# A change to a kernel

A Trainium2 kernel in raw Bass. Each change is traced through the code before it is run; then its result is given, and at the end why.

## The inputs

From the reference program:

~~~python
kernel_name = 'mk_metaformer_d1_conv_nchw256_r2_0886f8'
~~~

The reference program's inputs, by name, type and shape:

~~~text
x: float32 [16, 128, 32, 32]
L0_conv_w_qkv: float32 [768, 128]
L0_conv_w_out: float32 [128, 256]
L0_conv_b_out: float32 [128]
L0_ffn_Wr: float32 [128, 8]
L0_ffn_br: float32 [8]
L0_ffn_W1: float32 [8, 128, 128]
L0_ffn_b1: float32 [8, 128]
L0_ffn_g1: float32 [8, 128]
L0_ffn_be1: float32 [8, 128]
L0_ffn_m1: float32 [8, 128]
L0_ffn_v1: float32 [8, 128]
L0_ffn_W2: float32 [8, 128, 128]
L0_ffn_b2: float32 [8, 128]
L0_ffn_g2: float32 [8, 128]
L0_ffn_be2: float32 [8, 128]
L0_ffn_m2: float32 [8, 128]
L0_ffn_v2: float32 [8, 128]
L0_ffn_Wo: float32 [8, 128, 128]
L0_ffn_bo: float32 [8, 128]
~~~

## The kernel

This version passes the check below. Parts that the changes do not touch are left out, as marked.

~~~python
from contextlib import ExitStack
import numpy as np
import concourse.bass as bass
from concourse import mybir
F32 = mybir.dt.float32
F32R = mybir.dt.float32r
ALU = mybir.AluOpType
ACT = mybir.ActivationFunctionType
AX = mybir.AxisListType
IMAGES, C, SIDE = 16, 128, 32
PIXELS = SIDE * SIDE
CHUNKS = PIXELS // 128
HEADS, HEAD_DIM = 8, 32
LATENT = HEADS * HEAD_DIM
EXPERTS, HIDDEN = 8, 128
BANK = 512
LN_C_EPS, LN_T_EPS, BN_EPS = 1e-6, 1e-5, 1e-3
G1, V1, B1, M1, BE1, G2, V2, B2, M2, BE2 = range(10)
S1, T1, S2 = range(3)
MINUS_HALF, BN_EPS_K, ONE_C, MINUS_ONE = range(4)
CONSTANTS = {MINUS_HALF: -0.5, BN_EPS_K: BN_EPS, ONE_C: 1.0 / C, MINUS_ONE: -1.0}
TWO_MEAN, DIFFERENCE, SQUARES, BETWEEN, MINUS_MEAN, WITHIN, VARIANCE = range(7)
SHIFT, RSTD = range(2)
# ... lines 24 to 29 left out
def metaformer_kernel(nc, x, w_qkv, w_out, b_out, Wr, br, W1, W2, Wo, small, bo, ident_in, heads_in, out):
    SLOTS = IMAGES * EXPERTS
    L3_LAG = 4
# ... lines 33 to 40 stand in the diff
    with ExitStack() as ctx:
        def sb(name, shape, dt=F32):
            return ctx.enter_context(nc.sbuf_tensor(name, shape, dt))
        def sem(name):
            return ctx.enter_context(nc.semaphore(name))
        psum = ctx.enter_context(nc.psum_tensor("psum", [128, 8, BANK], F32))
        def banks(first, n):
            return psum[:, first:first + n, :].rearrange("p b n -> p (b n)")
        w_hi = sb("w_hi", [128, 3, EXPERTS, 128], F32R)
        w_lo = sb("w_lo", [128, 3, EXPERTS, 128], F32R)
        ident = sb("ident", [128, 128])
        t2 = sb("t2", [HIDDEN, EXPERTS])
        minus_t2 = sb("minus_t2", [HIDDEN, EXPERTS])
        t2_diag = sb("t2_diag", [HIDDEN, EXPERTS, EXPERTS + 1])
        bo_sb = sb("bo_sb", [EXPERTS, C])
# ... lines 56 to 61 stand in the diff
            return route_all[:, n].rearrange("p (n c) -> p n c", n=CHUNKS)
        heads = sb("heads", [128, 128])
        wqkv_sb = sb("wqkv_sb", [128, 6, C])
        wout_sb = sb("wout_sb", [C, LATENT])
        bout_sb = sb("bout_sb", [C, 1])
        wkT_hi = sb("wkT_hi", [C, LATENT], F32R)
        wkT_lo = sb("wkT_lo", [C, LATENT], F32R)
# ... lines 69 to 73 left out
        minus_mean = sb("minus_mean", [128, 128])
        xT = sb("xT", [128, CHUNKS, C])
        x1T = sb("x1T", [128, CHUNKS, C])
# ... lines 77 to 80 left out
        x_res = [sb(f"x_res{p}", [C, PIXELS]) for p in range(2)]
# ... lines 82 to 94 left out
        xn2T = sb("xn2T", [128, CHUNKS, C])
# ... lines 96 to 100 left out
        norms = sb("norms", [128, 4, 2, 2, CHUNKS])
        p_tok, p_chan, p_k, p_e, p_g = banks(0, 2), banks(2, 2), banks(4, 2), banks(6, 1), banks(7, 1)
        k_out = [p_k, p_tok]
        p_late = banks(6, 2)
# ... lines 105 to 114 left out
        x1_stored = [sem(f"x1_stored{p}") for p in range(2)]
        rows_stored, rows_loaded = [sem(f"rows_stored{p}") for p in range(2)], sem("rows_loaded")
        rows_turned, rows_moved = sem("rows_turned"), sem("rows_moved")
        xs_scaled, xs_made = sem("xs_scaled"), sem("xs_made")
        const_set = sem("const_set")
        wT_done, wkT_done, wk_hi_done, wk_moved = sem("wT_done"), sem("wkT_done"), sem("wk_hi_done"), sem("wk_moved")
        mean_done, wk_centred, w_centred, wout_turned = sem("mean_done"), sem("wk_centred"), sem("w_centred"), sem("wout_turned")
        by_head_done, by_head_moved = sem("by_head_done"), sem("by_head_moved")
        bn_step, cols_done, bcast_done, scaled = sem("bn_step"), sem("cols_done"), sem("bcast_done"), sem("scaled")
# ... lines 124 to 130 stand in the diff
        g_moved, max_done, negmax_done = sem("g_moved"), sem("max_done"), sem("negmax_done")
        rsum_done, y_moved, stats1_done, m_lo_done = sem("rsum_done"), sem("y_moved"), sem("stats1_done"), sem("m_lo_done")
        x1_done, xn_lo_done, stats2_done, norm2_first = sem("x1_done"), sem("xn_lo_done"), sem("stats2_done"), sem("norm2_first")
# ... lines 134 to 140 stand in the diff
                return dict(s=t + 3 < IMAGES, n=t + 2 < IMAGES, a=t + 1 < IMAGES, c=t >= 1, f=t >= 2, d=t >= 3)
            for t in range(4):
                step(t, t, **valid(t))
# ... lines 144 to 149 left out
        def scalar_share(image):
            return 4 if isinstance(image, int) and image >= SHARED else 2
        def in_count(u, r):
# ... lines 153 to 159 stand in the diff
        grown = sb("grown", [128, CHUNKS, EXPERTS])
        total = sb("total", [128, CHUNKS])
        share = sb("share", [128, CHUNKS])
        route = sb("route", [128, EXPERTS, CHUNKS])
        routeT = sb("routeT", [32 + EXPERTS, BANK])
        route_rows = heads[0:EXPERTS * CHUNKS, :]
        bias_out = x1T[:].rearrange("p n c -> p (n c)")
        sb("spacer_experts", [128, 104])
        xs_in = [sb(f"xs_in{p}", [C, PIXELS]) for p in range(2)]
        xs_hi = [sb(f"xs_hi{p}", [C, PIXELS], F32R) for p in range(2)]
# ... lines 170 to 174 left out
        feat_most = sb("feat_most", [C, PIXELS])
# ... lines 176 to 179 left out
        x_tokens = [xT[:], as_tokens(4), xs_in[1][:].rearrange("p (n c) -> p n c", c=C), as_tokens(5)]
        x1_tokens = [x1T[:], w_raw[:, 2]]
        last_tokens, spare_norm = as_tokens(5), as_tokens(4)
        def rstd_rows(t):
            return xs_in[0][:] if isinstance(t, int) and t < 4 else w_raw[:, 0].rearrange("p e h -> p (e h)")
        by_head = feat_most[:].rearrange("p (j n) -> p j n", j=2)
        woutT = xs_in[0][:, 0:LATENT]
        z1, z2, y = [banks(4, 2), banks(6, 2)], banks(0, 2), banks(2, 2)
        xs_loaded = [sem(f"xs_loaded{p}") for p in range(2)]
        route_stored = sem("route_stored")
# ... lines 190 to 196 stand in the diff
        bias_done, bias_moved, feat_most_moved = sem("bias_done"), sem("bias_moved"), sem("feat_most_moved")
# ... lines 198 to 204 stand in the diff
        def slots(engine, slot, begin=BRIDGED):
            period = 2 * EXPERTS
            first = L3_LAG + EXPERTS
            for s in range(begin, first):
                slot(s, s, s // EXPERTS)
            trips = (SLOTS - first) // period - 1
            with engine.Fori(0, trips) as i:
                for k in range(first, first + period):
# ... lines 213 to 219 left out
        def _(sp):
# ... lines 221 to 240 left out
            def store_rows(index, q):
                sp.wait_ge(rows_moved, index + 1)
                sp.dma_start(rows_dram[index].rearrange("o (r c) -> (o r) c", c=128), rows_out[q][:]).then_inc(rows_stored[q], 16)
            def step(t, r, s, n, a, c, f, d):
# ... lines 245 to 267 left out
                if at(t, IMAGES - 1):
                    sp.wait_ge(rows_stored[1], stored_count(5, 1))
                    sp.wait_ge(x1_stored[1], 16)
                    sp.wait_ge(g_done, IMAGES - 1)
                    sp.dma_start(xs_in[1][:], x1_dram[1]).then_inc(xs_loaded[1], 16)
                if not isinstance(t, int) or t >= 2:
                    sp.wait_ge(x1t_done, t - 1)
                sp.dma_start(x_res[p][:], x[t]).then_inc(res_loaded[p], 16)
                if c:
                    sp.wait_ge(x1_done, t)
                    sp.dma_start(x1_dram[t - 1], x_res[q][:]).then_inc(x1_stored[q], 16)
                if at(t, 2):
                    sp.wait_ge(bo_full_done, 1)
                    sp.dma_start(bo_full[32:32 + EXPERTS], bo_full[0:EXPERTS]).then_inc(bo_copied, 16)
                if at(t, IMAGES - 2):
                    load_rows(1)
            rounds(sp, step)
            for index in range(IMAGES, IMAGES + 4):
                store_rows(index, index % 2)
                if index == IMAGES + 1:
                    sp.wait_ge(x1_done, IMAGES)
                    sp.dma_start(x1_dram[IMAGES - 1], x_res[1][:]).then_inc(x1_stored[1], 16)
            sp.wait_ge(routeT_moved, 1)
            sp.dma_start(route_dram.rearrange("e (n p) -> (e n) p", p=128), route_rows).then_inc(route_stored, 16)
            sp.wait_ge(route_stored, 16)
            for n in range(2):
                sp.dma_start(routeT[32 * n:32 * n + EXPERTS], route_dram[:, BANK * n:BANK * (n + 1)]).then_inc(routeT_loaded, 16)
            for e in (2, 4, 3, 5, 6, 7, 0, 1):
                sp.dma_start(route_all[:, e, :], route_dram[e:e + 1, :].to_broadcast([128, PIXELS])).then_inc(route_loaded[e], 16)
            for p in range(2):
                sp.wait_ge(x1_stored[p], 16 * (IMAGES // 2))
                sp.wait_ge(rows_stored[p], 16 * (IMAGES // 2 + 2))
                sp.wait_ge(x1t_done, IMAGES)
                sp.dma_start(x_res[p][:], x1_dram[p]).then_inc(x1_loaded[p], 16)
            def load(b, p):
                sp.wait_ge(xs_lo_done, b - 1)
                sp.wait_ge(xs_hi_done, b - 1)
                sp.dma_start(xs_in[p][:], x1_dram[b]).then_inc(xs_loaded[p], 16)
                load_rows(b)
                sp.wait_ge(out_done, b - 1)
                sp.dma_start(out[b - 2], x_res[p][:]).then_inc(out_stored[p], 16)
                sp.wait_ge(out_stored[p], 8 * b - 8 * p)
                sp.dma_start(x_res[p][:], x1_dram[b]).then_inc(x1_loaded[p], 16)
# ... lines 311 to 322 left out
        def _(pe):
# ... lines 324 to 381 left out
            def products_by_head():
                for j in range(2):
                    for h, bank in enumerate((p_tok[:, 0:BANK], p_tok[:, BANK:PIXELS], p_e, p_g)):
                        rows_of_head = slice(HEAD_DIM * h, HEAD_DIM * (h + 1))
                        mm = pe.matmul(bank[:, 128 * j:128 * (j + 1)], wqkv_sb[rows_of_head, 4 + j, :],
                                       woutT[rows_of_head, 128 * j:128 * (j + 1)], start=True, stop=True)
                mm.then_inc(by_head_done, 1)
            def heads_out():
                for j in range(2):
                    for h in range(4):
                        mm = pe.matmul(p_g[32 * h:32 * (h + 1), 128 * j:128 * (j + 1)],
# ... lines 393 to 395 left out
            def add_m(q):
                for n in range(2):
# ... lines 398 to 400 left out
                    mm = pe.matmul(p_chan[:, px], mT_lo[:], xn_hi[q][:, px], start=False, stop=True)
                mm.then_inc(mx_done, 1)
            def turn_rows(t, k, bank):
                pe.wait_ge(ln_done, t + 3)
                wait(pe, rows_moved, t + 1)
                if bank is p_e and not at(t, -1):
                    pe.wait_ge(e_moved, 4 * t + 4)
                pe.transpose(bank[0:3 * CHUNKS, 384:512],
                             norms[:, k].rearrange("p f k n -> p (f k n)")[:, CHUNKS:4 * CHUNKS], ident[:]).then_inc(rows_turned, 1)
# ... lines 410 to 412 left out
            def spread_scales(dst, col):
                for e in range(EXPERTS):
                    mm = pe.transpose(dst[:, 128 * e:128 * (e + 1)], cols[:, col, e:e + 1].to_broadcast([128, 128]), ident[:])
                mm.then_inc(bcast_done, 1)
            def shift_weights():
                pe.wait_ge(scaled, 1)
                pe.wait_ge(first_cols_done, 1)
                for e in range(EXPERTS):
                    pe.transpose(p_chan[:, 128 * e:128 * (e + 1)], cols[:, T1, e:e + 1].to_broadcast([128, 128]), ident[:])
                    mm = pe.matmul(p_chan[:, 128 * e:128 * (e + 1)], minus_mean[:], w_raw[:, 0, e, :], start=False, stop=True,
                                   skip_group_check=True)
                mm.then_inc(shift_done, 1)
# ... lines 425 to 430 stand in the diff
                mm.then_inc(wo_t2_done, 1)
            def turn(dst, chunk):
                return turn_part(dst, 128, chunk)
            def turn_part(dst, rows, chunk, first=0, last=CHUNKS):
                for n in range(first, last):
                    mm = pe.transpose(dst[0:rows, 128 * n:128 * (n + 1)], chunk(n), ident[:])
                return mm
            def k_half(t, p, j):
# ... lines 439 to 449 left out
                for n in range(2):
# ... lines 451 to 453 left out
                    for w, xs in ((wkT_hi, xn_hi), (wkT_lo, xn_hi), (wkT_hi, xn_lo)):
                        mm = pe.matmul(k_out[j][:, px], w[:, half], xs[p][:, px],
                                       start=w is wkT_hi and xs is xn_hi, stop=xs is xn_lo)
                    mm.then_inc(k_done, 1)
            def turn_e(t, i):
# ... lines 459 to 463 left out
                for n in range(2):
                    chunk = 2 * i + n
                    for j in range(2):
                        mm = pe.transpose(e_out[i][:, 256 * n + 128 * j:256 * n + 128 * (j + 1)],
                                          ek[j][:, 128 * chunk:128 * (chunk + 1)], ident[:])
                mm.then_inc(e_done, 1)
            def add_g(t, r, i):
# ... lines 471 to 473 left out
                for n in range(2):
                    chunk = 2 * i + n
                    mm = pe.matmul(p_g[:, 0:LATENT], x_tokens[r][:, chunk, :], ekT[:, chunk, :],
                                   start=chunk == 0, stop=chunk == CHUNKS - 1)
                if i == 3:
                    mm.then_inc(g_done, 1)
            def layer(dst, which, e, hi, lo, first, last):
                for w, part in ((w_hi, hi), (w_lo, hi), (w_hi, lo)):
                    for n in range(2):
                        px = slice(BANK * n, BANK * (n + 1))
# ... lines 484 to 489 stand in the diff
                    mm = pe.matmul(dst[:, px], w[:, 0, s, :], part[:, px], start=w is w_hi and part is xs_hi[0],
                                   stop=part is xs_lo[0], skip_group_check=True)
                return mm
            def half_layer2(n):
                px = slice(BANK * n, BANK * (n + 1))
                for w, part in ((w_hi, h1_hi[0]), (w_lo, h1_hi[0]), (w_hi, h1_lo[0])):
                    mm = pe.matmul(z2[:, px], w[:, 1, 0, :], part[:, px], start=w is w_hi and part is h1_hi[0],
                                   stop=part is h1_lo[0], skip_group_check=True)
                return mm
            def layer1_into(dst, s):
                layer(dst, 0, s, xs_hi[0], xs_lo[0], True, True).then_inc(l1_done, 1)
            def layer1(s, k, image):
                e, p = k % EXPERTS, k // EXPERTS
                if e == 0:
                    pe.wait_ge(xs_lo_done, image + 1)
                wait(pe, h1_lo_done, s - 1)
                layer(z1[k % 2], 0, e, xs_hi[p], xs_lo[p], True, True).then_inc(l1_done, 1)
            def layer2(s, k):
                pe.wait_ge(h1_lo_done, s + 1)
                if isinstance(s, int) and s <= EARLY:
                    wait(pe, z2_moved, s)
                elif at(s, EARLY + 1):
                    pe.wait_ge(h2w_done, EARLY)
                elif not at(s, SLOTS - 1):
                    pe.wait_ge(h2w_done, s)
                layer(z1[(k + 1) % 2] if at(s, SLOTS - 1) else z2, 1, k % EXPERTS, h1_hi[k % 2], h1_lo[k % 2],
                      True, True).then_inc(l2_done, 1)
            def layer3(s, k, image):
# ... lines 518 to 524 left out
                if isinstance(s, int) and s == SLOTS - 1 + L3_LAG:
                    for n in range(2):
                        px = slice(BANK * n, BANK * (n + 1))
                        pe.wait_ge(last_low_done, n + 1)
                        for w, part in ((w_hi, h2_hi), (w_lo, h2_hi), (w_hi, h2_lo)):
                            mm = pe.matmul(y[:, px], w[:, 2, e, :], part[r][:, px], start=False, stop=part is h2_lo,
# ... lines 531 to 543 left out
            for j in range(2):
                mm = pe.transpose(p_chan[:, BANK + 128 * j:BANK + 128 * (j + 1)],
# ... lines 546 to 550 left out
            for k in range(2):
                mm = pe.transpose(p_chan[:, 128 * k:128 * (k + 1)], wqkv_sb[:, 2 + k, :], ident[:])
# ... lines 553 to 568 left out
            pe.wait_ge(h1_lo_done, 1)
            half_layer1(p_k, 1, 0)
            pe.wait_ge(y_moved, IMAGES)
            for j in range(2):
                mm = pe.matmul(p_g[:, 256:384], wqkv_sb[:, j, :], y_sb[:, j, :], start=j == 0, stop=j == 1)
            mm.then_inc(m_done, 1)
            half_layer1(p_k, 1, 1).then_inc(l1_done, 1)
# ... lines 576 to 578 left out
            turn_rows(IMAGES, 0, p_g)
            half_layer2(0)
            half_layer2(1).then_inc(l2_done, 1)
# ... lines 582 to 633 stand in the diff
                if exists(s):
                    layer1(s, k, image)
                if exists(s - 1):
                    layer2(s - 1, k - 1)
                if exists(s - L3_LAG):
                    layer3(s, k, image)
            slots(pe, slot, BRIDGED + 1)
        @block.scalar
        def _(act):
# ... lines 643 to 712 left out
            def norm2_high(image, k, tokens, out):
                act.wait_ge(ln_done, image + 6)
                wait(act, feat_done, image if out is xn2T else 0)
                for n in range(scalar_share(image)):
                    ins = nc.scalar.activation(out[:, n, :], tokens[:, n, :], ACT.Identity,
                                               bias=norms[:, k, SHIFT, 1, n:n + 1], scale=norms[:, k, RSTD, 1, n:n + 1])
                ins.then_inc(norm2_first, 1)
# ... lines 720 to 724 left out
            def move_rows(index, q, bank):
                act.wait_ge(rows_turned, index + 1)
                if not isinstance(index, int) or index >= 2:
                    act.wait_ge(rows_stored[q], stored_count(index, q) - 16)
                nc.scalar.activation(rows_out[q][:], bank[0:3 * CHUNKS, 384:512], ACT.Identity,
                                     bias=row_bias[:, 0:1]).then_inc(rows_moved, 1)
            def first_xs_high(b):
                act.wait_ge(xs_made, b + 1)
                nc.scalar.copy(xs_hi[b][:], xs_in[b][:]).then_inc(xs_hi_done, 1)
            def move_e(t, r, i):
# ... lines 735 to 738 left out
                for n in range(2):
                    chunk = 2 * i + n
                    ins = nc.scalar.activation(ekT[:, chunk, :], e_out[i][:, LATENT * n:LATENT * (n + 1)], ACT.Identity,
                                               scale=norms[:, (r + 2) % 4, RSTD, 0, chunk:chunk + 1])
                ins.then_inc(e_moved, 1)
# ... lines 744 to 751 left out
            def h1_high(s, k, src=None):
                r = k % 2
                act.wait_ge(l1_done, s + 1)
                wait(act, l2_done, s - 1)
                nc.scalar.activation(h1_hi[r][:], z1[r] if src is None else src, ACT.Relu).then_inc(h1_hi_done, 1)
# ... lines 757 to 762 stand in the diff
                wait(act, l3_done, s - RING + 1)
                nc.scalar.copy(h2_hi[r][:], h2w[r]).then_inc(h2_hi_done, 1)
            act.wait_ge(x0_turned, 1)
            nc.scalar.copy(x_tokens[0][:, 0:4, :], p_k[:, 0:BANK].rearrange("p (n c) -> p n c", c=C)).then_inc(x0_copied, 1)
            act.wait_ge(tx_done, 1)
            nc.scalar.copy(x_tokens[0][:, 4:CHUNKS, :], p_k[:, BANK:PIXELS].rearrange("p (n c) -> p n c", c=C)).then_inc(copy1_done, 1)
            act.wait_ge(wT_done, 1)
            nc.scalar.copy(woutT, p_chan[:, BANK:BANK + LATENT]).then_inc(wout_turned, 1)
            act.wait_ge(wkT_done, 1)
            nc.scalar.copy(wkT_hi[:], p_chan[:, 0:LATENT]).then_inc(wk_hi_done, 1)
            copy_x(1, 1, p_late)
            act.wait_ge(x0_scaled, 1)
            nc.scalar.copy(xn_hi[0][:, 0:BANK], x_in[0][:, 0:BANK]).then_inc(xn0_hi_done, 1)
            act.wait_ge(x0_scaled, 2)
            nc.scalar.copy(xn_hi[0][:, BANK:PIXELS], x_in[0][:, BANK:PIXELS]).then_inc(xn_hi_done, 1)
# ... lines 778 to 782 left out
            nc.scalar.copy(gT[:], p_g[:, 0:LATENT]).then_inc(g_moved, 1)
            move_rows(IMAGES, 0, p_e)
            norm2_high(IMAGES - 3, 0, x1_tokens[1], spare_norm)
            act.wait_ge(m_done, IMAGES)
            act.wait_ge(mx_done, IMAGES - 1)
            nc.scalar.copy(mT_hi[:], p_g[:, 256:384]).then_inc(m_hi_done, 1)
            move_rows(IMAGES + 1, 1, p_g)
            h1_high(1, 1, p_k)
# ... lines 791 to 818 stand in the diff
            def slot(s, k, image):
                if exists(s) and not at(s, BRIDGED):
                    h1_high(s, k)
                if exists(s - 2):
                    h2_high(s - 2, k - 2)
                if k % EXPERTS == 4 and exists(s + EXPERTS):
                    p = 1 - k // EXPERTS
                    act.wait_ge(xs_made, image + 2)
                    wait(act, l1_done, s - 4)
                    nc.scalar.copy(xs_hi[p][:], xs_in[p][:]).then_inc(xs_hi_done, 1)
            slots(act, slot)
        @block.vector
        def _(dve):
            flat = [w_raw[:, k].rearrange("p e h -> p (e h)") for k in range(3)]
            def step(t, r, s, n, a, c, f, d):
# ... lines 834 to 837 left out
                if c:
# ... lines 839 to 843 left out
                    for j in range(2):
                        ins = nc.vector.tensor_scalar(y_sb[:, j, :], p_g[:, 128 * j:128 * (j + 1)], rsum[:, j:j + 1], None, ALU.mult)
# ... lines 846 to 851 stand in the diff
                    halves(0, x_tokens[2], 2)
                if at(t, 1):
# ... lines 854 to 856 left out
                if at(t, 0):
                    dve.wait_ge(shift_done, 1)
                    dve.wait_ge(scaled, 1)
                    nc.vector.tensor_tensor(flat[0], flat[0], p_chan, ALU.add).then_inc(w1_shifted, 1)
                if c:
                    dve.wait_ge(m_hi_done, t)
                    nc.vector.tensor_tensor(mT_lo[:], p_g[:, 256:384], mT_hi[:].bitcast(F32), ALU.subtract).then_inc(m_lo_done, 1)
# ... lines 864 to 887 left out
            def scale_expert_input(b):
                nc.vector.tensor_tensor(xs_in[b][:], xs_in[b][:], rows[:, PIXELS:], ALU.mult).then_inc(xs_scaled, 1)
            def shift_expert_input(b):
                dve.wait_ge(xs_scaled, b + 1)
                nc.vector.tensor_tensor(xs_in[b][:], xs_in[b][:], rows[:, 0:PIXELS], ALU.add).then_inc(xs_made, 1)
# ... lines 893 to 896 left out
            def centre(k, n, order):
                nc.vector.tensor_reduce(w_mean[:, k:k + n], wqkv_sb[:, k:k + n, :], AX.X, ALU.add).then_inc(mean_done, 1)
                dve.wait_ge(mean_done, 2 * order + 1)
                nc.vector.tensor_scalar(w_mean[:, k:k + n], w_mean[:, k:k + n], 1.0 / C, None, ALU.mult).then_inc(mean_done, 1)
                dve.wait_ge(mean_done, 2 * order + 2)
                return nc.vector.tensor_tensor(wqkv_sb[:, k:k + n, :], wqkv_sb[:, k:k + n, :],
                                               w_mean[:, k:k + n].unsqueeze(2).to_broadcast([128, n, C]), ALU.subtract)
            def scale_weights(k):
                dve.wait_ge(expert_w, 6 * 16)
                dve.wait_ge(bcast_done, k + 1)
                nc.vector.tensor_tensor(flat[k], flat[k], p_chan, ALU.mult).then_inc(scaled, 1)
            def halves(k, tokens, image):
                halves_part(k, tokens, image, 0, CHUNKS).then_inc(stats_done[k], 1)
            def halves_part(k, tokens, image, first, last):
                dve.wait_ge((copy1_done, copy2_done)[k], image + 1)
# ... lines 912 to 924 stand in the diff
                    dve.wait_ge(stats_done[0], t + 3)
                if ks.stop == 2:
                    dve.wait_ge(stats_done[1], t - 2)
                wait(dve, ln_done, t + 2)
                nc.vector.tensor_tensor(o[:, TWO_MEAN], h[:, :, :, 1], h[:, :, :, 4], ALU.add)
                nc.vector.tensor_tensor(o[:, DIFFERENCE], h[:, :, :, 1], h[:, :, :, 4], ALU.subtract)
                nc.vector.tensor_tensor(o[:, SQUARES], h[:, :, :, 2], h[:, :, :, 5], ALU.add).then_inc(sums_done, 1)
# ... lines 932 to 935 left out
                nc.vector.scalar_tensor_tensor(out=o[:, WITHIN], in0=o[:, SQUARES], scalar=1.0 / C, in1=eps[:, ks],
                                               op0=ALU.mult, op1=ALU.add).then_inc(terms_done, 1)
# ... lines 938 to 947 left out
            def h1_low(s, k, src=None):
                r = k % 2
                dve.wait_ge(h1_hi_done, s + 1)
                nc.vector.scalar_tensor_tensor(out=h1_lo[r][:], in0=z1[r] if src is None else src, scalar=0.0, in1=h1_hi[r][:].bitcast(F32),
                                               op0=ALU.max, op1=ALU.subtract).then_inc(h1_lo_done, 1)
            def weigh(s, k):
                e = k % EXPERTS
                z, weights = z2, route_all[:, e, :]
                if isinstance(s, int) and s < EARLY:
                    dve.wait_ge(z2_moved, s + 1)
                    z = z2_early[s]
                else:
                    dve.wait_ge(l2_done, s + 1)
                    if at(s, SLOTS - 1):
# ... lines 962 to 968 stand in the diff
                wait(dve, h2_lo_done, s - RING + 1)
                nc.vector.scalar_tensor_tensor(out=h2w[k % RING], in0=z, scalar=minus_t2[:, e:e + 1], in1=weights,
                                               op0=ALU.max, op1=ALU.mult).then_inc(h2w_done, 1)
            def finish(b, p):
                dve.wait_ge(l3_done, EXPERTS * (b + 1))
                dve.wait_ge(x1_biased, b + 1)
                nc.vector.tensor_tensor(x_res[p][:], y, x_res[p][:], ALU.add).then_inc(out_done, 1)
            dve.wait_ge(const_set, CONSTANTS_SET)
# ... lines 977 to 980 left out
            for n in range(4, CHUNKS):
                ins = nc.vector.bn_stats(st[:, 0, n, :], x_tokens[0][:, n, :])
# ... lines 983 to 1006 left out
            for j in range(2):
                ins = nc.vector.tensor_scalar(y_sb[:, j, :], p_g[:, 128 * j:128 * (j + 1)], rsum[:, j:j + 1], None, ALU.mult)
            ins.then_inc(y_moved, 1)
            statistics(IMAGES + 1, OF_X1)
            dve.wait_ge(m_hi_done, IMAGES)
            nc.vector.tensor_tensor(mT_lo[:], p_g[:, 256:384], mT_hi[:].bitcast(F32), ALU.subtract).then_inc(m_lo_done, 1)
            dve.wait_ge(mx_done, IMAGES)
            dve.wait_ge(res_loaded[1], 8 * IMAGES)
            nc.vector.scalar_tensor_tensor(out=x_res[1][:], in0=p_chan, scalar=bout_sb[:, 0:1], in1=x_res[1][:],
                                           op0=ALU.add, op1=ALU.add).then_inc(x1_done, 1)
# ... lines 1017 to 1040 stand in the diff
            nc.vector.tensor_tensor(shifted[:], logits[:], top[:].unsqueeze(2).to_broadcast([128, CHUNKS, EXPERTS]),
                                    ALU.subtract).then_inc(step_done, 1)
            dve.wait_ge(grown_done, 1)
            nc.vector.tensor_reduce(total[:], grown[:], AX.X, ALU.add).then_inc(step_done, 1)
            dve.wait_ge(step_done, 4)
            nc.vector.reciprocal(share[:], total[:]).then_inc(step_done, 1)
# ... lines 1047 to 1057 stand in the diff
                if k % EXPERTS == L3_LAG and exists(s - EXPERTS):
                    finish(image - 1, 1 - k // EXPERTS)
                if exists(s):
                    h1_low(s, k)
                if exists(s - 1):
                    weigh(s - 1, k - 1)
# ... lines 1064 to 1071 left out
            for n, px in enumerate(LAST_PIECES):
                dve.wait_ge(l3_done, SLOTS + (n > 0))
                nc.vector.tensor_tensor(x_res[1][:, px], y[:, px], x_res[1][:, px], ALU.add).then_inc(last_done, 1)
        @block.gpsimd
        def _(pool):
            nc.gpsimd.memset(minus_mean[:], -1.0 / 128).then_inc(const_set, 1)
# ... lines 1078 to 1083 stand in the diff
            nc.gpsimd.memset(eps[:, 0], LN_C_EPS).then_inc(const_set, 1)
            nc.gpsimd.memset(eps[:, 1], LN_T_EPS).then_inc(const_set, 1)
            pool.wait_ge(const_set, CONSTANTS_SET - 1)
            nc.gpsimd.memset(row_bias[0:CHUNKS], 1.0).then_inc(const_set, 1)
            steps = [0]
            def bn(ins):
                steps[0] += 1
                ins.then_inc(bn_step, 1)
# ... lines 1092 to 1113 left out
            def statistics(t, k, ks):
# ... lines 1115 to 1117 left out
                ins = nc.gpsimd.tensor_tensor(norms[:, k, RSTD, ks], terms[:, VARIANCE, ks],
# ... lines 1119 to 1126 left out
            def norm2(image, k, src, out, chunks):
                pool.wait_ge(ln_done, image + 6)
                wait(pool, feat_done, min(image, IMAGES - 2) if isinstance(image, int) else image)
                nc.gpsimd.tensor_tensor(ln_wait[:], const[:, ONE_C, 0:CHUNKS], const[:, ONE_C, 0:CHUNKS], ALU.add)
                for n in chunks:
                    ins = nc.gpsimd.tensor_scalar(out[:, n, :], src[:, n, :], norms[:, k, RSTD, 1, n:n + 1],
                                                  norms[:, k, SHIFT, 1, n:n + 1], ALU.mult, ALU.add)
                ins.then_inc(norm2_last, 1)
# ... lines 1135 to 1138 left out
            def scale_xs(b, p):
                pool.wait_ge(xs_loaded[p], 8 * b + (8 if p else 16))
                pool.wait_ge(rows_loaded, 16 * b + 16)
                nc.gpsimd.tensor_tensor(xs_in[p][:], xs_in[p][:], rows[:, PIXELS:], ALU.mult).then_inc(xs_scaled, 1)
            def shift_xs(b, p):
                pool.wait_ge(xs_scaled, b + 1)
                nc.gpsimd.tensor_tensor(xs_in[p][:], xs_in[p][:], rows[:, 0:PIXELS], ALU.add).then_inc(xs_made, 1)
# ... lines 1146 to 1149 left out
            def split_low(b, p):
                pool.wait_ge(xs_hi_done, b + 1)
                nc.gpsimd.tensor_tensor(xs_lo[p][:], xs_in[p][:], xs_hi[p][:].bitcast(F32), ALU.subtract).then_inc(xs_lo_done, 1)
# ... lines 1153 to 1177 left out
            def add_feature(image, normed):
                pool.wait_ge(norm2_first, image + 1)
                pool.wait_ge(norm2_last, image + 1)
                wait(pool, feat_done, image)
                nc.gpsimd.tensor_tensor(feat[:], feat[:], normed[:], ALU.add).then_inc(feat_done, 1)
# ... lines 1183 to 1186 left out
            def bias_x1(b, p):
                pool.wait_ge(x1_loaded[p], 8 * b + (8 if p else 16))
                nc.gpsimd.tensor_tensor(x_res[p][:], x_res[p][:], bias_out, ALU.add).then_inc(x1_biased, 1)
# ... lines 1190 to 1201 stand in the diff
            def slot(s, k, image):
                if exists(s - 2) and not at(s, SLOTS + 1):
                    h2_low(s - 2, k - 2)
                if k % EXPERTS == 1 and exists(s + EXPERTS):
                    scale_xs(image + 1, 1 - k // EXPERTS)
                if k % EXPERTS == 3 and exists(s + EXPERTS):
                    shift_xs(image + 1, 1 - k // EXPERTS)
                if k % EXPERTS == 5 and exists(s + EXPERTS):
                    split_low(image + 1, 1 - k // EXPERTS)
# ... lines 1211 to 1245 left out
~~~

## The check

Each version is built for the chip and then run in the instruction-level simulator with its race detector on. The run must end, and the outputs must be finite and agree with the reference within bounds. A version can fail by a data race, a semaphore race, a deadlock, NaN or inf, wrong values, a read of memory that it has not written, or a refusal by the build. The simulator fills memory that was never written with NaN and refuses most reads of bytes that still belong to an earlier tile.

## Change 1, to the kernel above

~~~diff
--- before.py
+++ after.py
@@ -33,8 +33,9 @@
     RING = 4
     BRIDGED = 6
     EARLY = 4
+    ROUTER_AT = 24
     LAST_PIECES = [slice(0, BANK), slice(BANK, BANK + 256), slice(BANK + 256, PIXELS)]
-    CONSTANTS_SET = 8 + len(CONSTANTS)
+    CONSTANTS_SET = 9 + len(CONSTANTS)
     x1_dram = nc.dram_tensor("x1_scratch", [IMAGES, C, PIXELS], F32, kind="Internal").ap()
     rows_dram = nc.dram_tensor("rows_scratch", [IMAGES + 4, 1, 3 * PIXELS], F32, kind="Internal").ap()
     route_dram = nc.dram_tensor("route_scratch", [EXPERTS, PIXELS], F32, kind="Internal").ap()
@@ -56,6 +57,9 @@
         bo_full = sb("bo_full", [32 + EXPERTS, C])
         wr_sb = sb("wr_sb", [C, EXPERTS])
         br_sb = sb("br_sb", [128, EXPERTS])
+        wr_part = sb("wr_part", [C, EXPERTS])
+        wr_wide = sb("wr_wide", [C, ROUTER_AT + 32])
+        terms_sum = sb("terms_sum", [128, 3, CHUNKS, EXPERTS])
         feat = sb("feat", [128, CHUNKS, C])
         route_all = sb("route_all", [128, EXPERTS, PIXELS])
         def as_tokens(n):
@@ -124,7 +128,7 @@
         shift_done, w1_shifted, w_hi_done, w_split = sem("shift_done"), sem("w1_shifted"), sem("w_hi_done"), sem("w_split")
         k_done, tx_done, y_done = sem("k_done"), sem("tx_done"), sem("y_done")
         m_done, mx_done, e_done, g_done = sem("m_done"), sem("mx_done"), sem("e_done"), sem("g_done")
-        x1t_done, last_turned = sem("x1t_done"), sem("last_turned")
+        x1t_done = sem("x1t_done")
         exp_done, m_hi_done = sem("exp_done"), sem("m_hi_done")
         e_moved, xn_hi_done = sem("e_moved"), sem("xn_hi_done")
         copy1_done, copy2_done = sem("copy1_done"), sem("copy2_done")
@@ -134,7 +138,6 @@
         stats_done = [stats1_done, stats2_done]
         sums_done, terms_done, var_done = sem("sums_done"), sem("terms_done"), sem("var_done")
         rstd_done, ln_done = sem("rstd_done"), sem("ln_done")
-        norm2_middle = sem("norm2_middle")
         norm2_last, feat_done = sem("norm2_last"), sem("feat_done")
         def rounds(engine, step):
             def valid(t):
@@ -153,7 +156,7 @@
             return 4 * u - 4 * r + 16
         def stored_count(index, q):
             return 8 * index - 8 * q + 16
-        featT = xT[:].rearrange("p n c -> p (n c)")
+        router_shares = x1T[:].rearrange("p (g n) c -> p g (n c)", g=4)
         logits = sb("logits", [128, CHUNKS, EXPERTS])
         top = sb("top", [128, CHUNKS])
         shifted = sb("shifted", [128, CHUNKS, EXPERTS])
@@ -190,7 +193,7 @@
         route_loaded = [sem(f"route_loaded{e}") for e in range(EXPERTS)]
         x1_loaded = [sem(f"x1_loaded{p}") for p in range(2)]
         out_stored = [sem(f"out_stored{p}") for p in range(2)]
-        turned, feat_moved, logits_done, step_done = sem("turned"), sem("feat_moved"), sem("logits_done"), sem("step_done")
+        turned, step_done = sem("turned"), sem("step_done")
         grown_done, route_done, routeT_done, routeT_moved = sem("grown_done"), sem("route_done"), sem("routeT_done"), sem("routeT_moved")
         routeT_loaded = sem("routeT_loaded")
         spread = sem("spread")
@@ -198,7 +201,9 @@
         l1_done, l2_done, l3_done = sem("l1_done"), sem("l2_done"), sem("l3_done")
         h1_hi_done, h1_lo_done, z2_moved = sem("h1_hi_done"), sem("h1_lo_done"), sem("z2_moved")
         t2_ready, wo_t2_done, bo_full_done = sem("t2_ready"), sem("wo_t2_done"), sem("bo_full_done")
-        bo_copied = sem("bo_copied")
+        bo_copied, wr_scaled = sem("bo_copied"), sem("wr_scaled")
+        shares_done, shares_moved, shares_turned = sem("shares_done"), sem("shares_moved"), sem("shares_turned")
+        part_done = sem("part_done")
         h2w_done, h2_hi_done, h2_lo_done = sem("h2w_done"), sem("h2_hi_done"), sem("h2_lo_done")
         last_done, last_low_done = sem("last_done"), sem("last_low_done")
         xs_hi_done, xs_lo_done, x1_biased, out_done = sem("xs_hi_done"), sem("xs_lo_done"), sem("x1_biased"), sem("out_done")
@@ -425,6 +430,7 @@
             def shifts_through_wo():
                 pe.wait_ge(t2_ready, 1)
                 pe.wait_ge(by_head_moved, 2)
+                pe.matmul(p_g[:, 384:384 + EXPERTS], minus_mean[:], wr_sb[:], start=True, stop=True)
                 for e in range(EXPERTS):
                     mm = pe.matmul(p_g[0:EXPERTS, 256:384], t2_diag[:].rearrange("p e f -> p (e f)")[:, 8 * e:8 * (e + 1)],
                                    w_raw[:, 2, e, :], start=e == 0, stop=e == EXPERTS - 1)
@@ -484,6 +490,15 @@
                         mm = pe.matmul(dst[:, px], w[:, which, e, :], part[:, px],
                                        start=first and w is w_hi and part is hi, stop=last and part is lo, skip_group_check=True)
                 return mm
+            def router_product(first, source, column, start, stop):
+                for j in range(4):
+                    mm = pe.matmul(p_chan[32 * j:32 * (j + 1), first:first + 256], wr_wide[:, ROUTER_AT - column:ROUTER_AT - column + 32],
+                                   source[:, 256 * j:256 * (j + 1)], start=start, stop=stop, skip_group_check=True)
+                return mm
+            def turn_shares(k, first):
+                for n in range(2):
+                    mm = pe.transpose(p_chan[:, first + 128 * n:first + 128 * (n + 1)], router_shares[:, k, 128 * n:128 * (n + 1)], ident[:])
+                mm.then_inc(shares_turned, 1)
             def half_layer1(dst, s, n):
                 px = slice(BANK * n, BANK * (n + 1))
                 for w, part in ((w_hi, xs_hi[0]), (w_lo, xs_hi[0]), (w_hi, xs_lo[0])):
@@ -582,52 +597,47 @@
             pe.wait_ge(x1_done, IMAGES)
             pe.wait_ge(rows_moved, IMAGES + 2)
             turn(p_late, lambda n: x_res[1][:, 128 * n:128 * (n + 1)]).then_inc(x1t_done, 1)
-            layer2(1, 1)
+            pe.wait_ge(wr_scaled, 1)
+            router_product(0, x_res[0], 0, True, False)
+            router_product(0, x_res[1], EXPERTS, False, True).then_inc(shares_done, 1)
             pe.wait_ge(copy2_done, IMAGES)
-            turn_rows(IMAGES + 1, 1, p_g)
+            pe.wait_ge(feat_done, IMAGES - 2)
+            turn(p_late, lambda n: feat[:, n, :]).then_inc(turned, 1)
             pe.wait_ge(h1_lo_done, 2)
             layer1_into(p_k, 2)
-            pe.wait_ge(feat_done, IMAGES - 2)
-            pe.wait_ge(rows_moved, IMAGES + 3)
-            turn(p_late, lambda n: feat[:, n, :]).then_inc(turned, 1)
-            pe.wait_ge(norm2_middle, 1)
-            pe.wait_ge(norm2_last, IMAGES - 1)
-            turn(p_chan, lambda n: xn2T[:, n, :]).then_inc(last_turned, 1)
+            pe.wait_ge(feat_most_moved, 1)
+            pe.wait_ge(shares_moved, 1)
+            router_product(256, feat_most, 0, True, True).then_inc(shares_done, 1)
+            layer2(1, 1)
+            turn_shares(0, BANK)
+            turn_rows(IMAGES + 1, 1, p_chan[:, BANK:PIXELS])
+            pe.wait_ge(shares_moved, 2)
+            turn_shares(1, 0)
+            layer1_into(p_late, 3)
             layer2(2, 2)
-            pe.wait_ge(norm2_first, IMAGES - 1)
-            pe.wait_ge(norm2_last, IMAGES)
-            pe.wait_ge(feat_moved, 1)
-            turn(p_chan, lambda n: spare_norm[:, n, :]).then_inc(last_turned, 1)
-            pe.wait_ge(feat_most_moved, 1)
-            layer1_into(p_late, 3)
-            pe.wait_ge(feat_moved, 2)
-            for n in range(CHUNKS):
-                mm = pe.matmul(p_chan[:, EXPERTS * n:EXPERTS * (n + 1)], featT[:, 128 * n:128 * (n + 1)], wr_sb[:], start=True, stop=True)
-            mm.then_inc(logits_done, 1)
+            pe.wait_ge(route_done, 1)
+            pe.transpose(p_chan[0:EXPERTS * CHUNKS, 0:128], route[:].rearrange("p e n -> p (e n)"), ident[:]).then_inc(routeT_done, 1)
             turn_rows(IMAGES + 2, 2, p_chan[:, BANK:PIXELS])
             pe.wait_ge(h1_lo_done, 3)
+            turn(p_k, lambda n: route[:, 0, n:n + 1].to_broadcast([128, 128])).then_inc(spread, 1)
+            layer2(3, 3)
+            turn(p_late, lambda n: route[:, 1, n:n + 1].to_broadcast([128, 128])).then_inc(spread, 1)
+            pe.wait_ge(h2w_done, 1)
             layer1_into(p_k, 4)
-            layer2(3, 3)
-            pe.wait_ge(route_done, 1)
-            pe.transpose(p_chan[0:EXPERTS * CHUNKS, 0:128], route[:].rearrange("p e n -> p (e n)"), ident[:]).then_inc(routeT_done, 1)
-            pe.wait_ge(h1_lo_done, 4)
-            turn(p_late, lambda n: route[:, 0, n:n + 1].to_broadcast([128, 128])).then_inc(spread, 1)
-            pe.wait_ge(h1_lo_done, 5)
-            turn(p_k, lambda n: route[:, 1, n:n + 1].to_broadcast([128, 128])).then_inc(spread, 1)
-            layer2(4, 4)
-            pe.wait_ge(h2w_done, 1)
-            layer1_into(p_late, 5)
             pe.wait_ge(bo_copied, 16)
             pe.wait_ge(routeT_loaded, 2 * 16)
+            pe.wait_ge(routeT_moved, 1)
             pe.wait_ge(rows_moved, IMAGES + 4)
             for n in range(2):
                 tile = slice(32 * n, 32 * n + EXPERTS)
                 mm = pe.matmul(y[:, BANK * n:BANK * (n + 1)], bo_full[tile], routeT[tile], start=True, stop=True)
             mm.then_inc(bias_done, 1)
             pe.wait_ge(h2w_done, 2)
-            layer1(6, 6, 0)
+            layer1_into(p_late, 5)
+            layer2(4, 4)
             layer3(4, 4, 0)
             layer3(5, 5, 0)
+            layer1(6, 6, 0)
             layer2(5, 5)
             layer3(6, 6, 0)
             def slot(s, k, image):
@@ -757,6 +767,9 @@
             def z2_out(s):
                 act.wait_ge(l2_done, s + 1)
                 nc.scalar.copy(z2_early[s], z2).then_inc(z2_moved, 1)
+            def move_shares(k):
+                act.wait_ge(shares_done, k + 1)
+                nc.scalar.copy(router_shares[:, k], p_chan[:, 256 * k:256 * (k + 1)]).then_inc(shares_moved, 1)
             def h2_high(s, k):
                 r = k % RING
                 act.wait_ge(h2w_done, s + 2 if at(s, EARLY - 1) else s + 1)
@@ -791,28 +804,28 @@
             z2_out(0)
             act.wait_ge(x1t_done, IMAGES)
             nc.scalar.copy(last_tokens, p_late.rearrange("p (n c) -> p n c", c=C)).then_inc(copy2_done, 1)
+            move_shares(0)
+            act.wait_ge(turned, 1)
+            nc.scalar.copy(feat_most[:], p_late).then_inc(feat_most_moved, 1)
+            h1_high(2, 2)
+            move_shares(1)
             z2_out(1)
-            move_rows(IMAGES + 2, 0, p_g)
-            h1_high(2, 2)
-            act.wait_ge(turned, 1)
-            nc.scalar.mul(feat_most[:], p_late, 1.0 / IMAGES).then_inc(feat_most_moved, 1)
-            act.wait_ge(feat_done, IMAGES - 2)
-            norm2_high(IMAGES - 1, 2, last_tokens, spare_norm)
-            z2_out(2)
-            first_xs_high(1)
-            h1_high(3, 3)
+            move_rows(IMAGES + 2, 0, p_chan[:, BANK:PIXELS])
             act.wait_ge(step_done, 3)
             nc.scalar.activation(grown[:].rearrange("p n e -> p (n e)"), shifted[:].rearrange("p n e -> p (n e)"), ACT.Exp).then_inc(grown_done, 1)
-            move_rows(IMAGES + 3, 1, p_chan[:, BANK:PIXELS])
-            h1_high(4, 4)
+            h1_high(3, 3)
             act.wait_ge(routeT_done, 1)
             nc.scalar.copy(route_rows, p_chan[0:EXPERTS * CHUNKS, 0:128]).then_inc(routeT_moved, 1)
+            z2_out(2)
+            move_rows(IMAGES + 3, 1, p_chan[:, BANK:PIXELS])
+            h2_high(0, 0)
             z2_out(3)
-            h2_high(0, 0)
+            h1_high(4, 4)
             h2_high(1, 1)
-            h1_high(5, 5)
             act.wait_ge(bias_done, 1)
             nc.scalar.copy(bias_out, y).then_inc(bias_moved, 1)
+            first_xs_high(1)
+            h1_high(5, 5)
             h2_high(2, 2)
             h1_high(6, 6)
             h2_high(3, 3)
@@ -846,6 +859,11 @@
                     ins.then_inc(y_moved, 1)
                 if at(t, 0):
                     dve.wait_ge(wo_t2_done, 1)
+                    nc.vector.tensor_scalar(wr_part[:], wr_sb[:], 1.0 / IMAGES, None, ALU.mult).then_inc(part_done, 1)
+                    dve.wait_ge(part_done, 1)
+                    dve.wait_ge(const_set, CONSTANTS_SET)
+                    nc.vector.scalar_tensor_tensor(out=wr_wide[:, ROUTER_AT:ROUTER_AT + EXPERTS], in0=p_g[:, 384:384 + EXPERTS],
+                                                   scalar=1.0 / IMAGES, in1=wr_part[:], op0=ALU.mult, op1=ALU.add).then_inc(wr_scaled, 1)
                     nc.vector.tensor_tensor(bo_full[0:EXPERTS], p_g[0:EXPERTS, 256:384], bo_sb[:], ALU.add).then_inc(bo_full_done, 1)
                     centre(0, 2, 2)
                     scale_weights(0)
@@ -912,13 +930,6 @@
                 for n in range(first, last):
                     ins = nc.vector.bn_stats(st[:, k, n, :], tokens[:, n, :])
                 return ins
-            def norm2_part(image, k, tokens, out, chunks, done):
-                dve.wait_ge(ln_done, image + 6)
-                dve.wait_ge(feat_done, min(image, IMAGES - 2))
-                for n in chunks:
-                    ins = nc.vector.tensor_scalar(out[:, n, :], tokens[:, n, :], norms[:, k, RSTD, 1, n:n + 1],
-                                                  norms[:, k, SHIFT, 1, n:n + 1], ALU.mult, ALU.add)
-                ins.then_inc(done, 1)
             def statistics(t, ks):
                 h, o = st[:, ks], terms[:, :, ks]
                 if ks.start == 0:
@@ -962,7 +973,7 @@
                         z = z1[(k + 1) % 2]
                 if at(s, 0) or at(s, 1):
                     dve.wait_ge(spread, s + 1)
-                    weights = (p_late, p_k)[s]
+                    weights = (p_k, p_late)[s]
                 elif isinstance(s, int) and s < EXPERTS + 2:
                     dve.wait_ge(route_loaded[e], 16)
                 wait(dve, h2_hi_done, s - RING + 1)
@@ -1017,24 +1028,26 @@
             h1_low(1, 1, p_k)
             halves(1, last_tokens, IMAGES - 1)
             statistics(IMAGES + 2, OF_X1)
-            norm2_part(IMAGES - 2, 1, x1T, xn2T, range(4), norm2_middle)
             h1_low(2, 2)
-            dve.wait_ge(last_turned, 1)
-            dve.wait_ge(feat_most_moved, 1)
-            nc.vector.scalar_tensor_tensor(out=featT, in0=p_chan, scalar=1.0 / IMAGES, in1=feat_most[:],
-                                           op0=ALU.mult, op1=ALU.add).then_inc(feat_moved, 1)
-            dve.wait_ge(xs_loaded[1], 8 + 8)
-            dve.wait_ge(rows_loaded, 2 * 16)
-            scale_expert_input(1)
-            shift_expert_input(1)
-            dve.wait_ge(last_turned, 2)
-            dve.wait_ge(feat_moved, 1)
-            nc.vector.scalar_tensor_tensor(out=featT, in0=p_chan, scalar=1.0 / IMAGES, in1=featT,
-                                           op0=ALU.mult, op1=ALU.add).then_inc(feat_moved, 1)
-            h1_low(3, 3)
-            dve.wait_ge(logits_done, 1)
-            nc.vector.tensor_tensor(logits[:], p_chan[:, 0:CHUNKS * EXPERTS].rearrange("p (n e) -> p n e", e=EXPERTS),
-                                    br_sb[:].unsqueeze(1).to_broadcast([128, CHUNKS, EXPERTS]), ALU.add).then_inc(step_done, 1)
+            def by_pixel(columns):
+                return columns.rearrange("p (c j x) -> p j c x", c=2, j=4)
+            def by_chunk(tile):
+                return tile.rearrange("p (j c) e -> p j c e", j=4)
+            def factor(k):
+                return norms[:, k, RSTD, 1, :].rearrange("p (j c) -> p j c", j=4).unsqueeze(3).to_broadcast([128, 4, 2, EXPERTS])
+            dve.wait_ge(shares_turned, 1)
+            dve.wait_ge(ln_done, IMAGES + 4)
+            nc.vector.tensor_tensor(by_chunk(terms_sum[:, 0]), by_pixel(p_chan[:, BANK:BANK + 256])[:, :, :, 0:EXPERTS], factor(1), ALU.mult)
+            dve.wait_ge(shares_turned, 2)
+            nc.vector.tensor_tensor(by_chunk(terms_sum[:, 1]), by_pixel(p_chan[:, 0:256])[:, :, :, 0:EXPERTS],
+                                    by_chunk(br_sb[:].unsqueeze(1).to_broadcast([128, CHUNKS, EXPERTS])), ALU.add).then_inc(part_done, 1)
+            dve.wait_ge(part_done, 2)
+            nc.vector.tensor_tensor(terms_sum[:, 0], terms_sum[:, 0], terms_sum[:, 1], ALU.add)
+            dve.wait_ge(ln_done, IMAGES + 5)
+            nc.vector.tensor_tensor(by_chunk(terms_sum[:, 2]), by_pixel(p_chan[:, BANK:BANK + 256])[:, :, :, EXPERTS:2 * EXPERTS],
+                                    factor(2), ALU.mult).then_inc(part_done, 1)
+            dve.wait_ge(part_done, 3)
+            nc.vector.tensor_tensor(logits[:], terms_sum[:, 0], terms_sum[:, 2], ALU.add).then_inc(step_done, 1)
             dve.wait_ge(step_done, 1)
             nc.vector.tensor_reduce(top[:], logits[:], AX.X, ALU.max).then_inc(step_done, 1)
             dve.wait_ge(step_done, 2)
@@ -1047,11 +1060,12 @@
             dve.wait_ge(step_done, 5)
             nc.vector.tensor_tensor(route[:].rearrange("p e n -> p n e"), grown[:], share[:].unsqueeze(2).to_broadcast([128, CHUNKS, EXPERTS]),
                                     ALU.mult).then_inc(route_done, 1)
-            h1_low(4, 4)
+            h1_low(3, 3)
             weigh(0, 0)
             weigh(1, 1)
+            h1_low(4, 4)
+            weigh(2, 2)
             h1_low(5, 5)
-            weigh(2, 2)
             weigh(4, 4)
             weigh(3, 3)
             def slot(s, k, image):
@@ -1078,6 +1092,7 @@
             nc.gpsimd.memset(feat[:], 0.0).then_inc(const_set, 1)
             nc.gpsimd.memset(row_bias[:], 0.0).then_inc(const_set, 1)
             nc.gpsimd.memset(t2_diag[:], 0.0).then_inc(const_set, 1)
+            nc.gpsimd.memset(wr_wide[:], 0.0).then_inc(const_set, 1)
             for k, value in CONSTANTS.items():
                 nc.gpsimd.memset(const[:, k], value).then_inc(const_set, 1)
             nc.gpsimd.memset(norms[:], 0.0).then_inc(const_set, 1)
@@ -1190,12 +1205,13 @@
             norm2(IMAGES - 3, 0, x1_tokens[1], spare_norm, range(4, CHUNKS))
             statistics(IMAGES + 1, 1, OF_X1)
             add_feature(IMAGES - 3, spare_norm)
-            norm2(IMAGES - 2, 1, x1T, xn2T, range(4, CHUNKS))
             statistics(IMAGES + 2, 2, OF_X1)
-            norm2(IMAGES - 1, 2, last_tokens, spare_norm, range(4, CHUNKS))
-            split_low(1, 1)
+            pool.wait_ge(route_done, 1)
+            scale_xs(1, 1)
+            shift_xs(1, 1)
             h2_low(0, 0)
             h2_low(1, 1)
+            split_low(1, 1)
             h2_low(2, 2)
             pool.wait_ge(bias_moved, 1)
             h2_low(3, 3)
~~~

### Trace

1. Hunks, in order.
- `ROUTER_AT = 24`; `CONSTANTS_SET` rises by one.
- New SBUF `wr_part` [128,8], `wr_wide` [128,56], `terms_sum` [128,3,8,8].
- Semaphores `last_turned`, `norm2_middle`, `feat_moved`, `logits_done` go; `wr_scaled`, `shares_done/moved/turned`, `part_done` come.
- `featT` is replaced by `router_shares`, a view of `x1T` as [128,4,256].
- PE: one more matmul into `p_g[:, 384:392]` (bank 7); `router_product`, `turn_shares` on banks 2 and 3; tail reordered.
- ACT: `move_shares`, unscaled `feat_most`, tail reordered.
- DVE: `wr_wide` built at t=0; `norm2_part` gone; `weights` swapped; logits from `terms_sum`.
- Pool: memset of `wr_wide`; two `norm2` gone; `scale_xs/shift_xs(1,1)` moved here.

2. `const_set`: one more memset with `then_inc(const_set, 1)` matches 9 + 4 = 13. DVE waits `const_set >= CONSTANTS_SET` before writing `wr_wide[:, 24:32]`, so the zero fill precedes it. PE reads it behind `pe.wait_ge(wr_scaled, 1)`.

3. Bank 7 at t=0. The new matmul (start=True) precedes the `t2_diag` group, whose `start=e == 0` clears only bits; the Trainium skill's "PSUM — Partial Sum Buffer" states that data outside the written columns stays. `wo_t2_done` is on the last matmul, and matmuls complete in program order. DVE waits `wo_t2_done >= 1`. Who orders the load of `wr_sb` before this earlier read? The load and the early PE waits are in left-out lines; not decided here.

4. Shapes of `router_product`. Column 0 gives `wr_wide[:, 24:56]`, outputs 0..7 of each quadrant; column 8 gives `[:, 16:48]`, outputs 8..15. Both lie inside 56. Output partitions 0, 32, 64, 96, 256 columns, one bank. Each quadrant has its own start, then one accumulation: rows 0..7 hold image 14, rows 8..15 image 15. `by_pixel` yields chunk 2j+c, matching `by_chunk` and `factor`. Each DVE op has one PSUM input. `minus_mean` centres `wr`, so rstd·x·wr_centred equals the normalised product; the indices agree.

5. Bank 2 sequence.
- First products: behind `x1_done >= 16`, which the last DVE read of `p_chan` increments.
- `move_shares(0)` reads cols 0:256 after `shares_done >= 1`.
- Second product waits `shares_moved >= 1`; `move_shares(1)` waits `shares_done >= 2`; `turn_shares(1, 0)` waits `shares_moved >= 2`.
- The route transpose waits `route_done`, which follows the DVE reads through `part_done` and `step_done`.
- The bias matmul now waits `routeT_moved >= 1`.
This bank is ordered throughout.

6. Bank 3. `turn_shares(0, BANK)` writes bank 3 cols 0:256 and raises `shares_turned` to 1. The next PE call, `turn_rows(17, 1, p_chan[:, BANK:PIXELS])`, waits `ln_done >= 20`, `rows_moved >= 18`, and writes bank 3, partitions 0..23, cols 384:512. DVE waits `shares_turned >= 1` and `ln_done >= IMAGES + 4 = 20`, then reads `p_chan[:, 512:768]` on all 128 partitions. Is anything between the PE write and this DVE read? PE waits on no DVE semaphore there. DVE waits for `shares_turned >= 2`, which follows `turn_rows` on PE, only after this read is issued. Both are released by the same `shares_turned` event and `ln_done` 20. The columns are disjoint, the bank and quadrant 0 are shared. The Trainium skill's "PSUM — Partial Sum Buffer" states that two engines on one bank and quadrant collide even at disjoint columns. Unordered PE write against DVE read.

7. Bank 3, second pair. ACT `move_rows(18, 0, ...)` waits `rows_turned >= 19` and reads bank 3 cols 384:512. DVE reads bank 3 for `terms_sum[:, 0]` and again for `terms_sum[:, 2]` after `ln_done >= 21`. ACT has no wait on `part_done` before it; `step_done >= 3` comes after it. DVE has no wait on `rows_moved`. Read against read by two engines in one quadrant of a bank also collides by that page. The later `turn_rows(18, 2, ...)` sits behind `route_done` and is safe against DVE.

8. Same-engine neighbours on DVE. `terms_sum[:, 0]` is first written by the multiply with no increment; the next op increments `part_done` to 2 (1 came from t=0), and the add waits for 2. The in-place add has no increment; the following op raises 3, awaited before `logits`. Each read stands behind a wait on a later instruction of a strict FIFO queue, the counts 1, 2, 3 being right.

9. `x1T` as `router_shares`. `move_shares(0)` overwrites `x1T` columns 0:256 after `shares_done >= 1`. That follows PE's `x1_done >= 16` and `rows_moved >= 18`. The last old readers (`bn_stats` of image 14 on DVE) are in left-out lines; the removed `norm2(IMAGES - 2, ...)` readers are gone. The later write `bias_out` follows `bias_done`, after both `turn_shares` on PE.

10. `x_res[0]` as new PE operand. `x1_done >= 16` covers its write at image 14. SP reloads it after `routeT_moved`, behind the route transpose, hence after the products. No overlap is possible.

11. Banks 4 to 7.
- `turn(p_late, feat)`: behind `copy2_done >= 16`, the ACT read of `p_late`. The DVE `halves` read SBUF.
- `layer1_into(p_late, 3)`: behind `feat_most_moved >= 1`.
- Spread 0 into `p_k`: `h1_lo_done >= 3`. Spread 1 into `p_late`: `layer2(3, 3)` waited `h1_lo_done >= 4`.
- `layer1_into(p_k, 4)` waits `h2w_done >= 1`; slot 5 into `p_late` waits `>= 2`; both match the swapped `weights`.
- `layer1(6, ...)` waits `h1_lo_done >= 5`.
`weigh(0, 0)` reads `z2_early[0]` from SBUF, so one PSUM input only.

12. Cycles. DVE `h1_low(3)` now follows `route`; PE needs `h1_lo_done >= 4` only after the route transpose. ACT: `h1_high(2)` needs `l2_done >= 1`, given earlier. `z2_out(1)` needs `layer2(1)`, which waits `z2_moved >= 1`. `move_rows(18)` needs `turn_rows(17)` and `ln_done >= 20` from Pool, independent of ACT's later lines. `h1_high(3)` needs `layer1_into(p_late, 3)`, behind `shares_moved >= 2`. `layer2(2)` waits `z2_moved >= 2`, which precedes Exp on ACT. `h2_high(0)` follows `weigh(0)`. `scale_xs(1, 1)` waits `xs_loaded[1] >= 16`, `rows_loaded >= 32`, as the removed DVE waits did. Pool: `h2_low(0)`, `h2_low(1)`, then `split_low(1,1)` waits `xs_hi_done >= 2`, which ACT gives after `bias_moved`. The bias matmul needs `h2w_done >= 1`, `routeT_loaded`, `rows_moved >= 20`; none depends on Pool past `h2_low(1)`. `h2_high(3)` waits `h2w_done >= 5`: `weigh(4)` waits `h2_lo_done >= 1`, `weigh(3)` follows. No cycle appears.

13. Weighing. No cycle and no index error was found. Bank 3 carries two unordered cross-engine pairs in the printed lines: the PE transpose of `turn_rows(17)` against the first DVE read, and ACT `move_rows(18)` against both DVE reads. They are unordered on every schedule, though disjoint in columns. The early read of `wr_sb` is possible but undecided. The forecast is a PSUM bank conflict on bank 3, reported as a race.

Verdict before the run: it fails with a data race (chance of passing: 36 in 100).

### Result

The version failed with a data race.

~~~text
PsumBankConflict: PSUM bank conflict (core 0): DVE READ(psum) and the earlier PE WRITE(psum) both use PSUM bank 3, partitions 0-31, and nothing orders them: the earlier instruction is PE instruction #1231 and engine DVE is only synchronized with PE instructions through #1230.
Prior Instruction I-1775 :  PE Matmult wait:S[rows_moved]>=18 out=[dt.float32@psum_set+1920:[[4096, 24], [1, 128]]] in=[dt.float32@ident_set:[[128, 128], [1, 128]], dt.float32@norms_set+40:[[128, 128], [1, 24]]] start_tensor_calc=True stop_tensor_calc=True is_transpose=True tile_size=(128, 32) tile_position=(0, 0)  update:S[rows_turned]++1
Current Instruction I-4779 : DVE TensorTensor wait:S[ln_done]>=20 out=[dt.float32@terms_sum_set:[[192, 128], [1, 64]]] in=[dt.float32@psum_set+1536:[[4096, 128], [32, 4], [128, 2], [1, 8]], dt.float32@norms_set+56:[[128, 128], [1, 8], [0, 8]]] op=AluOpType.mult 
~~~

## Trying a fix

Step 6 found it: PE #1231 is `turn_rows(IMAGES + 1, ...)`, writing bank 3 behind `rows_moved` 18; DVE I-4779 reads it behind `ln_done` 20, synchronized through #1230. Repair: turn and move rows before `turn_shares(0, BANK)`, which also orders step 7's ACT read before both DVE reads.

~~~diff
--- before.py
+++ after.py
@@ -610,6 +610,7 @@
             router_product(256, feat_most, 0, True, True).then_inc(shares_done, 1)
             layer2(1, 1)
+            turn_rows(IMAGES + 1, 1, p_chan[:, BANK:PIXELS])
+            pe.wait_ge(rows_moved, IMAGES + 3)
             turn_shares(0, BANK)
-            turn_rows(IMAGES + 1, 1, p_chan[:, BANK:PIXELS])
             pe.wait_ge(shares_moved, 2)
             turn_shares(1, 0)
~~~

`shares_turned` now follows both the row transpose and, through `rows_moved` 19, ACT's read. The new wait closes no visible cycle: ACT reaches `move_rows(IMAGES + 2, ...)` after `shares_done` 2 and `layer2(1, 1)`, both issued earlier, and `ln_done` 20 needs no share. The remaining risk is a later fault in the reordered tail, such as an alias or a wait in a left-out line, which this stop would have hidden. Chance of passing: 80 in 100.

The patched version passed the check.

The run confirms that both bank 3 pairs are ordered and that the new wait makes no deadlock; no run tested the swap and the wait apart, and the patched version was not run on a chip. The patch cures the fault. It gives up the overlap of `turn_shares(0, BANK)` with ScalarE's work up to `move_rows(IMAGES + 2, ...)`. No other printed place needs mending: `turn_rows(IMAGES + 2, ...)` stands behind `route_done`.

## Why change 1 failed

The deciding rule is the one that the Trainium skill's "PSUM — Partial Sum Buffer" gives: two engines must be kept apart per bank and 32-partition quadrant, even at disjoint columns. Before the change this transpose wrote `p_g`, and the `terms_sum` reads of bank 3 did not exist.

A chip would be exposed too: where the accesses overlap in time, that page gives a collision error and mostly wrong reads (not run on a chip).

The trace in hindsight. Step 6 decided it: it named the pair in the message, and its finding holds. One detail of it is wrong: the PE transpose is not released by `shares_turned`. It waits for `rows_moved` 18 and `ln_done` 20, and only follows in PE's queue the instruction that raises `shares_turned`.

Step 7's second pair, ScalarE `move_rows` against the VectorE reads of bank 3, was not reported, since the run stopped at the first conflict. The patched version orders it as well, so no run showed that pair alone.

Steps 3 (the load of `wr_sb`) and 9 (the last readers of `x1T`) rested on left-out lines. The patched version keeps that matmul and `move_shares(0)` as they were and passed with the race detector on, so neither is a fault that the check finds.

To carry over. When a change brings an access to a PSUM bank that another engine reads or writes in the same stretch, check for a semaphore chain between the two per bank and 32-partition quadrant, for two reads as well; disjoint columns do not separate them, and a wait on the previous PE instruction does not cover the next one.
